# A change to a kernel

A Trainium2 kernel in raw Bass for eight cores. Each change is traced through the code before it is run; then its result is given, and at the end why.

## The inputs

From the reference program:

~~~python
kernel_name = 'mk_macaron_d2_jaxref_r8_4c7148'
~~~

The reference program's inputs, by name, type and shape, before any split over the cores:

~~~text
L0_attn_x_bld: float32 [8, 512, 128]
L0_attn_Wq: float32 [128, 16, 64]
L0_attn_Wkv_down: float32 [128, 32]
L0_attn_Wk_up: float32 [32, 16, 64]
L0_attn_Wv_up: float32 [32, 16, 64]
L0_attn_Wout: float32 [16, 64, 128]
L0_ffn_W1: float32 [128, 512]
L0_ffn_b1: float32 [512]
L0_ffn_W2: float32 [512, 128]
L0_ffn_b2: float32 [128]
L1_attn_W_attn: float32 [128, 384]
L1_attn_W_proj: float32 [128, 128]
L1_ffn_w_gate: float32 [352, 128]
L1_ffn_w_up: float32 [352, 128]
L1_ffn_w_down: float32 [128, 352]
~~~

## The kernel

This version passes the check below. Parts that the changes do not touch are left out, as marked.

~~~python
from contextlib import ExitStack
import numpy as np
import concourse.bass as bass
from concourse import mybir
F32 = mybir.dt.float32
F32R = mybir.dt.float32r
BF16 = mybir.dt.bfloat16
U32 = mybir.dt.uint32
ALU = mybir.AluOpType
ACT = mybir.ActivationFunctionType
AX = mybir.AxisListType.X
P = 128
CORES = 8
B, L, D = 1, 512, 128
T = L // P
INTER = 512
C1 = INTER // P
H = 16
G = 4
NG = H // G
LD, HD = 32, 64
HD2 = 8
# ... lines 23 to 27 left out
NEG = -1e30
ROWS = 96
UNITS = 10
PCOL = (0, 512, 1024, 896)
# ... lines 32 to 35 left out
NAT_PIECES = (((0, 3, 0),), ((0, 0, 0), (0, 2, 128)), ((1, 3, 0),), ((1, 0, 0), (1, 2, 128)),
              ((0, 1, 0), (1, 1, 256)))
MAIN_PIECES = (((0, 0, 0),), ((1, 0, 0),), ((0, 1, 0), (0, 3, 384)), ((1, 1, 0), (1, 3, 384)),
# ... lines 39 to 48 left out
        self.scale, self.inv, self.mg = scale, inv, mg
class LayerSems:
    def __init__(self, sem, i):
# ... lines 52 to 58 left out
        self.res = sem(f"l{i}_res")
# ... lines 60 to 66 left out
class AttentionSems(LayerSems):
    def __init__(self, sem, i):
        LayerSems.__init__(self, sem, i)
        self.q = sem(f"l{i}_q")
        self.qh = sem(f"l{i}_qh")
        self.ql = sem(f"l{i}_ql")
        self.nat = sem(f"l{i}_nat")
        self.mx = sem(f"l{i}_mx")
        self.ml = sem(f"l{i}_ml")
        self.mt = sem(f"l{i}_mt")
        self.mr = sem(f"l{i}_mr")
        self.main = sem(f"l{i}_main")
        self.ex = sem(f"l{i}_ex")
# ... lines 80 to 88 left out
        self.kh = sem(f"l{i}_kh")
        self.kl = sem(f"l{i}_kl")
        self.pk = sem(f"l{i}_pk")
        self.vp = sem(f"l{i}_vp")
        self.qst = [sem(f"l{i}_qst{j}") for j in range(2)] if i == 1 else None
# ... lines 94 to 106 stand in the diff
class Fp4Sems(LayerSems):
    def __init__(self, sem, i):
        LayerSems.__init__(self, sem, i)
        self.pq = sem(f"l{i}_pq")
# ... lines 111 to 118 left out
def decay_table():
# ... lines 120 to 124 left out
    for j in range(T):
        dist = np.arange(L - P * j)[None, :] - np.arange(P)[:, None]
        table[:, PCOL[j]:PCOL[j] + L - P * j] = np.where(
# ... lines 128 to 135 left out
def wait(eng, sem, count):
    if count > 0:
        eng.wait_ge(sem, count)
# ... lines 139 to 141 left out
    for _ in range(times):
# ... lines 143 to 149 left out
        last = dve.bn_stats(k.stats[:, t, :], k.x[:, t, :])
# ... lines 151 to 156 left out
        last = dve.bn_aggr(k.mv[:, t, :], k.stats[:, t, :])
# ... lines 158 to 168 left out
        last = dve.tensor_scalar(k.nrm[:, t, :], k.x[:, t, :], k.mv[:, t, 0:1],
                                 k.rstd[:, t:t + 1], ALU.subtract, ALU.mult)
# ... lines 171 to 178 left out
        last = pe.transpose(bank[:, n * P:(n + 1) * P], src[:, t, :], k.ident[:, :])
    last.then_inc(s.tr, 1)
def turned(act, k, s, a, bank):
    act.wait_ge(s.tr, a + 1)
    act.activation(k.nT[:, cols_of(a)], bank[:, 0:HT * P], ACT.Copy).then_inc(s.nT, 1)
# ... lines 184 to 190 left out
        last = pe.matmul(out, k.w1[:, c * P:(c + 1) * P], k.nT[:, cols_of(a)],
                         start=True, stop=True)
        if c % 2 == 1:
            last.then_inc(s.hp, 1)
def mlp_down(pe, k, s, a):
    pe.wait_ge(s.h, C1 * (a + 1))
    for n, t in enumerate(tiles_of(a)):
# ... lines 198 to 208 left out
def mlp_bias(pool, k, s, a):
    pool.wait_ge(s.n, a + 1)
    pool.tensor_tensor(k.x[:, half_of(a), :], k.x[:, half_of(a), :],
                       k.b2[:, :].unsqueeze(1).to_broadcast([P, HT, D]), ALU.add).then_inc(s.xb, 1)
def mlp_residual(dve, k, s, a):
    dve.wait_ge(s.y, a + 1)
    dve.wait_ge(s.xb, a + 1)
    xs = k.x[:, half_of(a), :].rearrange("p t d -> p (t d)")
    dve.scalar_tensor_tensor(xs, k.bank[5 + 2 * a][:, 0:HT * P], 0.5, xs, ALU.mult, ALU.add)\
# ... lines 218 to 224 stand in the diff
    pair, u = divmod(n - PAIR_UNITS - 1, PAIR_UNITS)
    return pair if u == 0 and 0 <= pair < 2 * NG else None
def project_at(n):
    g, u = divmod(n - 4, UNITS)
    return g + 2 if u == 0 and 0 <= g < NG - 2 else None
def group_done(n, latent, after):
    g, u = divmod(n - main_lag(latent) - (UNITS - 1) - after, UNITS)
    return g if u == 0 and 0 <= g < NG else None
def steps(latent):
# ... lines 234 to 254 stand in the diff
    lag = main_lag(latent)
    spare = Spare(k)
    free = [[], []]
    def take(*readers):
        i = spare.next
        for sem, count in free[i]:
            wait(pe, sem, count)
        free[i] = readers
        return spare.take()
# ... lines 264 to 277 stand in the diff
                if g == 0:
                    pe.wait_ge(s.kl, 1)
# ... lines 280 to 295 stand in the diff
            where, what = out[:, first:first + P], mask[:, :]
        else:
            step = diagonals[1] - first
            where = out[:, :].rearrange("p (n c) -> p n c", c=P)[:, first // P::step // P, :]
            what = mask[:, :].unsqueeze(1).to_broadcast([P, 2, P])
        return pe.matmul(where, k.ident_b[:, :], what, start=False, stop=True)
    def maxima(pair):
        out = take((s.ml, pair + 1))
        g, h = divmod(2 * pair, G)
# ... lines 305 to 338 stand in the diff
            for h in range(G):
                c = PCOL[j] + (t - j) * P
                last = row_sum(g, h, t, k.probs[:, g % 2, h, c:c + P],
                               (j, t) == (KEY_ORDER[0], 0) and (latent or g % SET == 0),
                               (j, t) == (KEY_ORDER[-1], T - 1) and g % SET == SET - 1)
# ... lines 344 to 350 stand in the diff
        for t in range(1, T):
            for h in range(G):
                last = row_sum(g, h, t, k.psum[:, g % 2, h, (t - 1) * P:t * P], False,
                               (g, t) == (SET - 1, T - 1))
        if g < NG - 2:
            last.then_inc(s.den, 1)
    def values(g, j):
        if j == KEY_ORDER[0]:
            if g < NG - 1:
                wait(pe, s.yt, g)
            else:
                pe.wait_ge(s.mx, ALL_UNITS)
            if latent:
                pe.wait_ge(s.ln, 1)
            else:
                pe.wait_ge(s.v, 1)
# ... lines 367 to 373 stand in the diff
            else:
                c = (G * g + h) * HD2
                val, pr = k.v5[:, j, c:c + 32], k.pdec
            w = L - j * P if latent else min(L - j * P, (T - 1) * P)
            parts = ((0, w, j == KEY_ORDER[0]),)
            if not latent and j == KEY_ORDER[1]:
                parts = ((0, w - P, False), (w - P, w, False))
            for c0, c1, first in parts:
                last = pe.matmul(k.bank[VALUE_BANKS[g]][h * 32:(h + 1) * 32, j * P + c0:j * P + c1], val,
                                 pr[:, g % 2, h, PCOL[j] + c0:PCOL[j] + c1],
                                 start=first, stop=(j == KEY_ORDER[-1]))
        if j == KEY_ORDER[-1]:
            last.then_inc(s.pv, 1)
    def project(g):
        out = take((s.qh, g + 1), (s.ql, g + 1))
        pe.matmul(out[:, :], k.wqk[:, g, :, :].rearrange("p c j -> p (c j)"), k.nT[:, :],
                  start=True, stop=True).then_inc(s.q, 1)
    def project_all(w, done, hi, lo):
        out = take((hi, 1), (lo, 1))
        pe.matmul(out[:, :], w[:, :], k.nT[:, :], start=True, stop=True).then_inc(done, 1)
    def latent_rows():
        out = take((s.kh, 1), (s.kl, 1))
        pe.matmul(out[0:ROWS, :], k.wkv[:, :, :].rearrange("p a c -> p (a c)"), k.nT[:, :],
                  start=True, stop=True).then_inc(s.pk, 1)
    def all_values():
        out = take((s.ln if latent else s.v, 1))
        w = LD if latent else D
        for t in range(T):
# ... lines 402 to 410 left out
        project(1)
    else:
        project_all(k.wk5, s.pk, s.kh, s.kl)
# ... lines 414 to 427 stand in the diff
        pair = maxima_at(n)
        if pair is not None:
            maxima(pair)
        for i, j in enumerate(KEY_ORDER):
            g = group_done(n, latent, VALUES_AFTER[not latent] + 2 * i)
# ... lines 433 to 437 left out
        for i, j in enumerate(KEY_ORDER):
# ... lines 439 to 441 left out
        if n == ALL_UNITS + lag - 2:
            sums(NG - 1, KEY_ORDER[0])
        if n == ALL_UNITS + lag - 1 and latent:
            sums_of_tiles(NG - 2)
        if n == ALL_UNITS + SPREAD_AFTER:
            pe.wait_ge(s.mx, ALL_UNITS)
            pe.wait_ge(s.ml, 2 * NG)
            for a in HALVES:
                att_spread(pe, k, s, 0, a)
        if n < lag:
            warm(pe, k, 3, WARM["natural"])
    if latent:
        values(NG - 1, KEY_ORDER[0])
    for j in KEY_ORDER[1:]:
        sums(NG - 1, j)
    if not latent:
        for g in range(NG - 1):
            for i, j in enumerate(KEY_ORDER):
                if UNITS * g + lag + UNITS - 1 + VALUES_AFTER[1] + 2 * i >= ALL_UNITS + lag:
                    values(g, j)
        values(NG - 1, KEY_ORDER[0])
# ... lines 463 to 469 stand in the diff
    return range(SET * which, SET * (which + 1))
def att_spread(pe, k, s, which, a):
    pe.wait_ge(s.rd, which + 1)
    if which == 1:
        pe.wait_ge(s.yt, NG - 1)
    out = k.bank[SPREAD_BANKS[which][a]]
    for n, g in enumerate(groups_of(which)):
        for m, t in enumerate(tiles_of(a)):
# ... lines 478 to 490 left out
def att_tail_tensor(pe, k, s, latent, after_half):
    pe.wait_ge(s.ex, ALL_UNITS)
# ... lines 493 to 502 left out
def att_scalar(act, k, s, latent, after_values=None):
    lag = main_lag(latent)
    spare = Spare(k)
    def maxima(pair):
        bank = spare.take()
        act.wait_ge(s.mt, pair + 1)
        wait(act, s.mst[pair % 2], 32 * (pair // 2))
        act.activation(k.mrow[:, 0, pair % 2, :], bank[0:2 * T, 0:P], ACT.Copy).then_inc(s.mr, 1)
    def exps(n):
        g, u = divmod(n, UNITS)
        if u == 0:
            wait(act, s.den, g - 1)
            if latent:
                wait(act, s.ps, 3 * (g - 1))
                wait(act, s.pv, g - 1)
            else:
                wait(act, s.dc, g - 1)
                wait(act, s.dd, g - 1)
        act.wait_ge(s.main, n + 1)
# ... lines 522 to 528 stand in the diff
            act.activation(k.probs[:, g % 2, head, PCOL[j]:PCOL[j] + 512], src[:, :], ACT.Exp)\
               .then_inc(s.ex, 1)
    def project(g):
        bank = spare.take()
        act.wait_ge(s.q, g + 1)
        wait(act, s.qst[g % 2], 48 * (g // 2))
        act.activation(k.qpair[:, 2 * (g % 2), :], bank[:, :], ACT.Copy).then_inc(s.qh, 1)
    def project_all(i, done, hi):
# ... lines 537 to 548 stand in the diff
        act.activation(k.kst[0:ROWS, 0, :], bank[0:ROWS, :], ACT.Copy).then_inc(s.kh, 1)
    def all_values():
        bank = spare.take()
        act.wait_ge(s.vp, 1)
        if latent:
            act.activation(k.latn[:, :, :].rearrange("p t c -> p (t c)"),
                           bank[:, 0:T * LD], ACT.Copy).then_inc(s.ln, 1)
        else:
            act.activation(k.v5[:, :, 0:D], bank[:, :].rearrange("p (t c) -> p t c", t=T),
                           ACT.Copy).then_inc(s.v, 1)
    def weighted(g):
        act.wait_ge(s.pv, g + 1)
        act.activation(k.yT[:, g, :], k.bank[VALUE_BANKS[g]][:, :], ACT.Copy).then_inc(s.yt, 1)
# ... lines 562 to 567 left out
    else:
        project_all(0, s.pk, s.kh)
        project_all(2, s.q, s.qh)
    all_values()
# ... lines 572 to 580 stand in the diff
            exps(n - lag)
        g = project_at(n) if latent else None
        if g is not None:
            project(g)
        pair = maxima_at(n)
        if pair is not None:
            maxima(pair)
        g = group_done(n, latent, VALUES_AFTER[not latent] + 2 * T)
# ... lines 589 to 594 left out
def att_vector(dve, k, s, latent):
    spare = Spare(k)
    def top(n):
        g, u = divmod(n, UNITS)
        dve.wait_ge(s.nat, n + 1)
# ... lines 600 to 606 stand in the diff
                src[:, 0:len(pieces) * w].rearrange("p (h c) -> p h c", c=w), AX, ALU.max, negate=True)
        else:
            for h, i, c in pieces:
                last = dve.tensor_reduce(k.nmax[:, g % 2, j + h, i:i + 1], src[:, c:c + (i + 1) * P],
                                         AX, ALU.max, negate=True)
        last.then_inc(s.mx, 1)
    def low_maxima(pair):
        bank = spare.take()
        dve.wait_ge(s.mr, pair + 1)
        wait(dve, s.mst[pair % 2], 32 * (pair // 2))
        dve.tensor_tensor(k.mrow[:, 1, pair % 2, :], bank[0:2 * T, 0:P],
                          k.mrow[:, 0, pair % 2, :].bitcast(F32), ALU.subtract).then_inc(s.ml, 1)
    def project(g):
        bank = spare.take()
        dve.wait_ge(s.qh, g + 1)
        wait(dve, s.qst[g % 2], 48 * (g // 2))
        c = 2 * (g % 2)
        dve.tensor_tensor(k.qpair[:, c + 1, :], bank[:, :], k.qpair[:, c, :].bitcast(F32),
                          ALU.subtract).then_inc(s.ql, 1)
    def project_all(i, hi, lo):
        bank = spare.take()
        dve.wait_ge(hi, 1)
        dve.tensor_tensor(k.split[:, i + 1, :], bank[:, :], k.split[:, i, :].bitcast(F32),
                          ALU.subtract).then_inc(lo, 1)
    def latent_rows():
        bank = spare.take()
        dve.wait_ge(s.kh, 1)
        lo = k.kst[64:96, 0, :]
        dve.tensor_tensor(lo, bank[64:96, :], lo.bitcast(F32), ALU.subtract).then_inc(s.kl, 1)
    def decays(pair):
        g, heads = pair // 2, DVE_DECAYS[pair // 2]
        own = [h for h in heads if h // 2 == pair % 2]
        if own:
            decay(dve, k, s, g, own, s.dd if own[-1] == heads[-1] else None, PARTS)
    lag = main_lag(latent)
    if latent:
        project(0)
        latent_rows()
        project(1)
    else:
# ... lines 647 to 652 stand in the diff
        g = project_at(n - 1) if latent else None
        if g is not None:
            project(g)
        pair = maxima_at(n - 1)
        if pair is not None:
            low_maxima(pair)
        if not latent:
            pair, u = divmod(n - lag - PAIR_UNITS - DECAY_AFTER, PAIR_UNITS)
# ... lines 661 to 665 left out
        for pair in (2 * NG - 2, 2 * NG - 1):
            decays(pair)
INVERSE_AT = 38
def att_inverse(dve, k, s, latent, which):
    dve.wait_ge(s.den, SET if which == 0 else NG - 1 if latent else NG)
    if which == 0:
        dve.wait_ge(k.row_masks, 1)
# ... lines 673 to 680 left out
    dve.scalar_tensor_tensor(k.rparts[:, :], k.rhigh[:, :].bitcast(F32), k.minus_low[:, :],
                             k.rden[:, :], ALU.mult, ALU.add).then_inc(s.rd, 1)
def att_normalise(dve, k, s, which):
    dve.wait_ge(s.yt, SET * (which + 1))
    for a in HALVES:
        dve.wait_ge(s.bc, 2 * which + a + 1)
        y = k.yT[:, SET * which:SET * (which + 1), cols_of(a)]
        dve.tensor_tensor(y, y, k.bank[SPREAD_BANKS[which][a]][:, :].rearrange("p (g c) -> p g c", g=SET),
                          ALU.mult).then_inc(s.yn, 1)
def att_residual(dve, k, s, a):
    dve.wait_ge(s.out, a + 1)
    xs = k.x[:, half_of(a), :].rearrange("p t d -> p (t d)")
    dve.tensor_tensor(xs, k.bank[2 + a][:, 0:HT * P], xs, ALU.add).then_inc(s.res, 1)
def decay(eng, k, s, g, heads, done, pieces):
    wait(eng, s.pv, g - 1)
    for pair in sorted({h // 2 for h in heads}):
        for c0, c1 in pieces:
            eng.wait_ge(s.ex, UNITS * g + PAIR_UNITS * pair + PIECE_UNITS[c1])
            for h in heads:
                if h // 2 == pair:
                    last = eng.tensor_tensor(k.pdec[:, g % 2, h, c0:c1], k.probs[:, g % 2, h, c0:c1],
                                             k.decay[:, c0:c1], ALU.mult)
# ... lines 703 to 729 stand in the diff
        pool.wait_ge(s.ps, n + 1)
        pool.tensor_tensor(out[:, :, P:], out[:, :, P:], p[:, :, PCOL[2]:PCOL[2] + 2 * P], ALU.add)\
            .then_inc(s.ps, 1)
        pool.wait_ge(s.ps, n + 2)
# ... lines 734 to 747 stand in the diff
    def copies(g):
        c, heads = 2 * (g % 2), slice(G * g, G * g + G)
        def high(r):
            sp.wait_ge(s.qh, g + 1)
            sp.dma_start(k.stack[r:r + LD, heads, :].bitcast(F32), k.qpair[:, c, :].bitcast(F32))\
              .then_inc(s.qst[g % 2], 16)
        def low():
            sp.wait_ge(s.ql, g + 1)
            sp.dma_start(k.stack[LD:2 * LD, heads, :].bitcast(F32), k.qpair[:, c + 1, :].bitcast(F32))\
              .then_inc(s.qst[g % 2], 16)
        return high, low
    def rows(pair):
        heads = slice(2 * pair, 2 * pair + 2)
        att_sync_maxima(sp, k, s, pair, [k.stack[ROWS + r:ROWS + r + 1, heads, :] for r in range(2)])
    for g in range(2):
        high, low = copies(g)
        high(0)
        high(2 * LD)
        low()
    (high2, low2), (high3, low3) = copies(2), copies(3)
    rows(0)
    high2(0)
    high2(2 * LD)
    rows(1)
    low2()
    rows(2)
    high3(0)
    high3(2 * LD)
    rows(3)
    low3()
    for pair in range(4, 2 * NG):
        rows(pair)
def att_sync_maxima(sp, k, s, pair, rows):
    for r, ready in enumerate((s.mr, s.ml)):
        sp.wait_ge(ready, pair + 1)
        sp.dma_start(rows[r].bitcast(F32), k.mrow[:, r, pair % 2, :].bitcast(F32))\
# ... lines 784 to 803 stand in the diff
def unit_h(a):
    return 2 + a
UNIT_BLOCKS = (HT * D // BLK,) * 2 + (HT * FI // BLK,) * 2
# ... lines 807 to 823 left out
def fp4_gate_up(pe, k, s, a, before):
    pe.wait_ge(s.nT, a + 1)
    wait(pe, s.hm, HT * a)
    if a == 0:
        pe.wait_ge(before.res, 2)
# ... lines 829 to 833 left out
def fp4_turn_product(pe, k, s, a):
    ready = rounded(pe, s, unit_h(a))
    wait(pe, s.hT, HT * a)
# ... lines 837 to 851 left out
def fp4_gate(act, k, s, a):
    wait(act, s.hm, HT * a)
# ... lines 854 to 856 left out
def fp4_copy_product(act, k, s, a):
    wait(act, s.dn, a)
    for n in range(HT):
        bank = k.bank[4 + n]
        act.wait_ge(s.ht, HT * a + n + 1)
        act.activation(k.hqT[0:FR, n, FT - 1, :], bank[0:FR, (FT - 1) * P:FT * P], ACT.Copy)
        act.activation(k.hqT[:, n, 0:FT - 1, :].rearrange("p c t -> p (c t)"),
                       bank[:, 0:(FT - 1) * P], ACT.Copy).then_inc(s.hT, 1)
def fp4_quantise(dve, s, unit, ready, src, xn, q, out):
# ... lines 866 to 877 left out
    for h, i in tiles:
        dve.wait_ge(s.dq, n + (h + 3))
        dve.reciprocal(q.inv[:, i], q.scale[:, i]).then_inc(s.dq, 1)
# ... lines 881 to 917 left out
def fp4_residual(dve, k, s, a):
    dve.wait_ge(s.dn, a + 1)
    xs = k.x[:, half_of(a), :].rearrange("p t d -> p (t d)")
    dve.scalar_tensor_tensor(xs, k.bank[7 - a][:, 0:HT * P], 0.5, xs, ALU.mult, ALU.add)\
       .then_inc(s.res, 1)
def fp4_round(pool, s, unit, xn, q, out):
# ... lines 924 to 929 left out
    pool.tensor_tensor(out[:, i, :], xn[:, i, :],
                       q.scale[:, i].unsqueeze(2).to_broadcast([P, i.stop, BLK]), ALU.mult)\
# ... lines 932 to 937 left out
def build(nc, a):
    ctx = ExitStack()
    with ctx:
        k = Buffers()
        def sb(name, shape, dt=F32):
            return ctx.enter_context(nc.sbuf_tensor(name, shape, dt))
        def sem(name):
            return ctx.enter_context(nc.semaphore(name))
        k.bank = [ctx.enter_context(nc.psum_tensor(f"bank{i}", [P, 512], F32)) for i in range(8)]
        k.x = sb("x", [P, T, D])
        k.ident = sb("ident", [P, P])
        k.ident_b = sb("ident_b", [P, P], BF16)
        k.mask_q = sb("mask_q", [P, P], BF16)
# ... lines 951 to 957 stand in the diff
        k.b2 = sb("b2", [P, D])
        k.wkv = sb("wkv", [P, 3, LD])
        k.wqk = sb("wqk", [P, NG, LD, G])
        k.wvo = sb("wvo", [P, NG, D])
        k.dsel = sb("dsel", [P, T * NG, LD])
        k.bsel = sb("bsel", [P, T * NG, P], F32R)
        k.wq5 = sb("wq5", [P, P])
# ... lines 965 to 971 stand in the diff
        k.stats = sb("stats", [P, T, 6])
        k.mv = sb("mv", [P, T, 2])
        k.ve = sb("ve", [P, T])
# ... lines 975 to 981 stand in the diff
        k.latn = sb("latn", [P, T, LD])
        k.v5 = sb("v5", [P, T, D + 32 - HD2])
# ... lines 984 to 992 stand in the diff
        k.rparts = sb("rparts", [P, P], F32R)
        k.minus_low = sb("minus_low", [P, 1])
        low = sb("low", [P, G, T * NG])
        k.gate_act = sb("gate_act", [P, 2])
        k.probs = sb("probs", [P, 2, G, PW])
        k.arena = sb("arena", [P, 2 * G * PW])
        k.pdec = k.arena[:, :].rearrange("p (a h c) -> p a h c", a=2, h=G)
        k.psum = k.arena[:, 2048:2048 + 2 * G * 3 * P].rearrange("p (a h c) -> p a h c", a=2, h=G)
# ... lines 1001 to 1016 left out
        k.xq = cut(T, D)
        def quant_buffers(n):
            nb = n // BLK
            return Quant(scale=cut(nb), inv=cut(nb), mg=cut(n).rearrange("p (n c) -> p n c", c=BLK))
# ... lines 1021 to 1023 left out
        flat = k.probs[:, :, :, :].rearrange("p a h c -> p (a h c)")
        cut = cutter(flat)
        wout = cut(H // 2, D)
        wqT, wkT, wvT = cut(H // 2, P), cut(H // 2, LD), cut(H // 2, LD)
        bsel_raw = cut(T * NG, P)
# ... lines 1029 to 1032 left out
        v, w_n = (w.rearrange("p (n c) -> p n c", c=BLK) for w in (w4, wn))
        on_blocks = [P, WCOLS // BLK, BLK]
        kinds = (MlpSems, AttentionSems, MlpSems, Fp4Sems, AttentionSems, Fp4Sems)
        S = [kinds[i](sem, i) for i in range(len(kinds))]
# ... lines 1037 to 1044 stand in the diff
        k.loaded, k.row_masks, k.ld_rest, k.act_w = (ld_x0, ld_x1), row_masks, ld_rest, act_w
        block = ctx.enter_context(nc.Block())
        x_dram = a["L0_attn_x_bld"].rearrange("b (t p) d -> p (b t) d", p=P)
        out_dram = a["out"].rearrange("b (t p) d -> p (b t) d", p=P)
        def load(eng, dst, src, done):
            eng.dma_start(dst, src).then_inc(done, 16)
        @block.sync
        def _(sp):
            load(sp, k.x[:, half_of(0), :], x_dram[:, half_of(0), :], ld_x0)
            load(sp, k.x[:, half_of(1), :], x_dram[:, half_of(1), :], ld_x1)
            load(sp, k.w1[:, :], a["L0_ffn_W1"], ld_mlp)
            sp.dma_start(k.b1[:, :], a["L0_ffn_b1"].rearrange("(c p) -> p c", p=P),
                         allow_slow_non_contiguous=True).then_inc(ld_mlp, 16)
            load(sp, k.w2[:, :, :], a["L0_ffn_W2"].rearrange("(c p) n -> p c n", p=P), ld_mlp)
            load(sp, k.b2[:, :], a["L0_ffn_b2"].rearrange("(o n) -> o n", o=1).to_broadcast([P, D]),
                 ld_mlp)
            for i in range(3):
                load(sp, k.wkv[:, i, :], a["L0_attn_Wkv_down"], ld_rest)
            sp.wait_ge(zeroed, 1)
            gate = w4[:, 0:FT * P].rearrange("p (c n) -> p c n", c=FT)
            up = w4[:, FT * P:2 * FT * P].rearrange("p (c n) -> p c n", c=FT)
            for w, n in ((gate, "L1_ffn_w_gate"), (up, "L1_ffn_w_up")):
                load(sp, w[:, 0:FT - 1, :], a[n][0:(FT - 1) * P, :].rearrange("(c p) n -> p c n", p=P),
                     ld_w4)
                load(sp, w[0:FR, FT - 1, :], a[n][(FT - 1) * P:FI, :], ld_w4)
            load(sp, w4[:, 2 * FT * P:], a["L1_ffn_w_down"], ld_w4)
            load(sp, wattn[:, :], a["L1_attn_W_attn"], ld_l4)
            load(sp, k.wv5[:, :], a["L1_attn_W_attn"][:, 2 * D:], ld_l4)
            load(sp, k.decay[:, :], a["decay"], ld_l4)
            sp.wait_ge(zeroed, 2)
            for h in range(H):
# ... lines 1076 to 1086 stand in the diff
                sp.dma_start(out_dram[:, half_of(h), :], k.x[:, half_of(h), :]).then_inc(stored, 16)
            sp.wait_ge(stored, 32)
        @block.gpsimd
        def _(pool):
            pool.memset(k.half_neg[:, :], -0.5)
            pool.memset(k.ident[:, :], 0.0).then_inc(by_pool, 1)
            pool.wait_ge(by_pool, 1)
            pool.affine_select(out=k.ident[:, :], in_=k.ident[:, :], compare_op=ALU.not_equal, fill=1.0,
                               base=0, pattern=[[-1, P]], channel_multiplier=1).then_inc(made, 1)
            pool.memset(w4, 0.0).then_inc(zeroed, 1)
# ... lines 1097 to 1099 left out
            pool.tensor_scalar(k.b2[:, :], k.b2[:, :], 0.5, 1.0, ALU.mult, ALU.mult)\
                .then_inc(by_pool, 1)
            pool.wait_ge(by_pool, 2)
            for h in HALVES:
                mlp_bias(pool, k, S[0], h)
            pool.memset(k.wp5[:, :, :], 0.0).then_inc(zeroed, 1)
            pool.memset(k.ident_b[:, :], 0.0)
            pool.memset(k.mask_q[:, :], 0.0)
            pool.memset(k.mask_k[:, :], 0.0)
# ... lines 1109 to 1115 stand in the diff
                pool.affine_select(out=k.ident_b[:, :], in_=k.ident_b[:, :], compare_op=ALU.not_equal,
                                   fill=1.0, base=0, pattern=[[-1, P]], channel_multiplier=1)\
                    .then_inc(picked, 1)
                pool.affine_select(out=k.mask_q[:, :], in_=k.mask_q[:, :], compare_op=ALU.is_ge,
                                   fill=NEG, base=0, pattern=[[-1, P]], channel_multiplier=1)\
                    .then_inc(picked, 1)
                pool.affine_select(out=k.mask_k[:, :], in_=k.mask_k[:, :], compare_op=ALU.is_ge,
                                   fill=NEG, base=0, pattern=[[1, P]], channel_multiplier=-1)\
                    .then_inc(picked, 1)
                pool.affine_select(out=low[:, :, :], in_=low[:, :, :], compare_op=ALU.not_equal, fill=-1.0,
                                   base=-T * NG, pattern=[[-32, G], [-1, T * NG]], channel_multiplier=1)\
                    .then_inc(picked, 1)
                ln_rstd(pool, k, S[1], 0)
                for part in range(2):
                    own = k.dsel[:, :, part * T * NG:(part + 1) * T * NG]
                    pool.affine_select(out=own, in_=own, compare_op=ALU.not_equal, fill=1.0, base=0,
                                       pattern=[[1, T * NG], [-1, T * NG]], channel_multiplier=0)\
                        .then_inc(picked, 1)
                ln_rstd(pool, k, S[1], 1)
                sel = bsel_raw[:, :, :].rearrange("p g (h c) -> p g h c", h=G)
                for part in range(2):
                    if part == 1:
                        pool.wait_ge(picked, 7)
                    pool.affine_select(out=sel, in_=sel, compare_op=ALU.not_equal, fill=1.0,
                                       base=-T * NG * part,
                                       pattern=[[-1, T * NG], [-32, G], [0, LD]], channel_multiplier=1)\
# ... lines 1142 to 1162 stand in the diff
            pool.tensor_tensor(wn, wn, wmg, ALU.subtract).then_inc(w4q, 1)
            pool.wait_ge(w4q, 2)
            pool.tensor_tensor(v, w_n, wscale.unsqueeze(2).to_broadcast(on_blocks), ALU.mult)\
# ... lines 1166 to 1184 left out
        def _(act):
# ... lines 1186 to 1191 left out
            act.wait_ge(made, 1)
# ... lines 1193 to 1195 left out
            def score_weights(odd):
                act.wait_ge(pe_w, odd + 1)
                act.activation(
# ... lines 1199 to 1201 left out
                    ACT.Copy, scale=float(HD) ** -0.5)
# ... lines 1203 to 1208 left out
            act.activation(k.wvo[:, :, :].rearrange("p g d -> p (g d)"), k.bank[0][:, :], ACT.Copy)\
               .then_inc(act_w, 1)
            def selector():
                act.wait_ge(picked, 8)
                act.activation(k.bsel[:, :, :], bsel_raw[:, :, :], ACT.Copy)
            att_scalar(act, k, S[1], True, selector)
            act.wait_ge(ld_l4, 16 * (3 + H))
# ... lines 1216 to 1218 left out
            act.wait_ge(w4t, 1)
            for i in range(2):
                act.activation(k.wgu[:, i, :], k.bank[i][:, 0:FI], ACT.Copy)
# ... lines 1222 to 1227 stand in the diff
                                      wattn[:, c + LD:c + D].rearrange("p (g r) -> p g r", g=NG - 1),
                                      ACT.Copy, scale=scale)
            last.then_inc(act_w, 1)
# ... lines 1231 to 1236 left out
            act.activation(k.gate_act[:, 0:1], k.half_neg[:, 0:1], ACT.Silu)
            gated(S[3])
            act.activation(k.gate_act[:, 0:1], k.half_neg[:, 0:1], ACT.Exp)
            att_scalar(act, k, S[4], False)
            act.activation(k.gate_act[:, 0:1], k.half_neg[:, 0:1], ACT.Silu)
            gated(S[5])
        @block.vector
        def _(dve):
# ... lines 1245 to 1249 left out
            def scale_weights():
                dve.wait_ge(ld_w4, 80)
                link(dve.tensor_reduce(wscale, v, AX, ALU.max, apply_absolute_value=True))
                link(dve.tensor_scalar(wscale, wscale, 1.0 / 6.0, 1e-12, ALU.mult, ALU.max))
                link(dve.reciprocal(winv, wscale))
                link(dve.tensor_scalar(winv, winv, TIES_DOWN, None, ALU.mult))
            def magnify_weights():
                link(dve.tensor_tensor(w_n, v, winv.unsqueeze(2).to_broadcast(on_blocks), ALU.mult))
                link(dve.tensor_scalar(wmg.bitcast(U32), wn.bitcast(U32), 0x7F800000, None,
                                       ALU.bitwise_and))
                dve.tensor_scalar(wmg, wmg, 1.0, MAGIC, ALU.max, ALU.mult).then_inc(w_scaled, 1)
            def low_rows():
                dve.wait_ge(picked, 4)
# ... lines 1263 to 1271 stand in the diff
                for h in HALVES:
                    fp4_product(dve, k, s, h)
                for h in HALVES:
# ... lines 1275 to 1313 left out
        def _(pe):
            pe.wait_ge(made, 1)
            warm(pe, k, 0, WARM["start"])
            def score_weights(odd):
                rows = slice(odd * HD, (odd + 1) * HD)
# ... lines 1319 to 1333 left out
            for h in range(H):
                rows = slice((h % 2) * HD, (h % 2 + 1) * HD)
# ... lines 1336 to 1342 left out
            pe.wait_ge(picked, 6)
# ... lines 1344 to 1363 left out
            def gated(s, before, last):
# ... lines 1365 to 1371 left out
                for h in HALVES:
                    if h == 1:
                        pe.wait_ge(s.sg, 2 * HT)
                        warm(pe, k, 0, WARM["second"])
                    fp4_turn_product(pe, k, s, h)
                    fp4_down(pe, k, s, h)
            gated(S[3], S[2], False)
            warm(pe, k, 2, WARM["norm"])
# ... lines 1380 to 1386 stand in the diff
_WEIGHTS = ['L0_attn_Wq', 'L0_attn_Wkv_down', 'L0_attn_Wk_up', 'L0_attn_Wv_up',
            'L0_attn_Wout', 'L0_ffn_W1', 'L0_ffn_b1', 'L0_ffn_W2', 'L0_ffn_b2', 'L1_attn_W_attn',
            'L1_attn_W_proj', 'L1_ffn_w_gate', 'L1_ffn_w_up', 'L1_ffn_w_down']
def rows_of_head_pairs(name, w):
# ... lines 1391 to 1393 left out
    return w.reshape(w.shape[0], H // 2, 2 * HD).transpose(2, 1, 0)
def kernel(**inputs):
# ... lines 1396 to 1401 left out
    aps["L0_attn_x_bld"] = nc.dram_tensor("in_x", (B, L, D), F32, kind="ExternalInput").ap()
# ... lines 1403 to 1413 left out
~~~

## The check

Each version is built for the chip and then run in the instruction-level simulator with its race detector on. The run must end, and the outputs must be finite and agree with the reference within bounds. A version can fail by a data race, a semaphore race, a deadlock, NaN or inf, wrong values, a read of memory that it has not written, or a refusal by the build. The simulator fills memory that was never written with NaN and refuses most reads of bytes that still belong to an earlier tile.

## Change 1, to the kernel above

~~~diff
--- before.py
+++ after.py
@@ -94,13 +94,10 @@
         self.mst = [sem(f"l{i}_mst{j}") for j in range(2)]
         if i == 1:
             self.ps = sem(f"l{i}_ps")
-            self.mk = sem(f"l{i}_mk")
             self.ln = sem(f"l{i}_ln")
         else:
             self.kin = [sem(f"l{i}_kin{j}") for j in range(2)]
             self.qin = [sem(f"l{i}_qin{j}") for j in range(2)]
-            self.kz = sem(f"l{i}_kz")
-            self.kzp = sem(f"l{i}_kzp")
             self.dc = sem(f"l{i}_dc")
             self.dd = sem(f"l{i}_dd")
             self.v = sem(f"l{i}_v")
@@ -218,7 +215,8 @@
        .then_inc(s.res, 1)
 ALL_UNITS = NG * UNITS
 PAIR_UNITS = UNITS // 2
-PAIR_ROWS = 4
+TERMS = 4
+MAX_ROW = TERMS - 1
 def main_lag(latent):
     return 11 if latent else 13
 def maxima_at(n):
@@ -234,21 +232,21 @@
     return range(ALL_UNITS + main_lag(latent))
 class Spare:
     def __init__(self, k):
-        self.k, self.next = k, 0
+        self.k, self.next, self.step = k, 0, 1
     def take(self):
         i = self.next
-        self.next = 1 - i
+        self.next = (i + self.step) % 2
         return self.k.bank[6 + i]
+    def hold(self):
+        self.next, self.step = 1, 0
 VALUE_BANKS = (4,) * (NG - 1) + (1,)
-VALUES_AFTER = (3, 5)
+VALUES_AFTER = (2, 5)
 TILE_SUMS_AFTER = 10
 SUMS_AFTER = (-2, 1, 3, 3)
 KEY_ORDER = (0, 1, 3, 2)
 KEYS_DONE = (7, 9, 10, 9)
-PAIR_KEYS_DONE = (2, 4, 5, 4)
 DVE_DECAYS = ((3,), (3,), (1, 3), (2, 3))
 DECAY_AFTER = 2
-ACT_MASKS = 2
 def att_turn(pe, k, s, a):
     turn(pe, k, s, a, k.bank[4 + a], k.nrm, lambda n: pe.wait_ge(s.n, a + 1))
 def att_tensor(pe, k, s, latent):
@@ -264,14 +262,13 @@
     def queries(rows, g, j, c0, n):
         if latent:
             return k.stack[0:rows, G * g + j, c0:c0 + n]
-        return k.qpair[0:rows, g, c0:c0 + n]
+        return k.qpair[32 * j:32 * j + 32, g, c0:c0 + n]
     def keys(rows, g, j, c0, n):
         if latent:
             return k.kst[0:rows, 0, c0:c0 + n]
-        return k.stack[0:rows, G * g + j, c0:c0 + n]
-    def natural(n):
+        return k.kst[32 * j:32 * j + 32, g, c0:c0 + n]
+    def natural(n, mask=True):
         g, u = divmod(n, UNITS)
-        out = k.bank[u % 2]
         if u == 0:
             if latent:
                 pe.wait_ge(s.qst[g % 2], 48 * (g // 2 + 1))
@@ -280,16 +277,29 @@
                     pe.wait_ge(k.act_w, 1)
             else:
                 pe.wait_ge(s.qin[g > 0], 16 * 3)
-                pe.wait_ge(s.kz, g + 1)
-                pe.wait_ge(s.kzp, g + 1)
+                pe.wait_ge(s.kin[g > 0], 16 * 3)
         wait(pe, s.mx, n - 1)
-        pieces = NAT_PIECES[u % 5]
-        for h, i, c in pieces:
+        for h, i, c in NAT_PIECES[u % 5]:
             j = 2 * (u // 5) + h
             w = (i + 1) * P
-            pe.matmul(out[:, c:c + w], queries(ROWS, g, j, i * P, P), keys(ROWS, g, j, 0, w),
-                      start=(h, i, c) == pieces[0], stop=False)
-        forbid(out, [c + i * P for _, i, c in pieces], k.mask_q).then_inc(s.nat, 1)
+            bank, c, first = place(u, h, c, u % 2, 7)
+            pe.matmul(bank[:, c:c + w], queries(ROWS, g, j, i * P, P), keys(ROWS, g, j, 0, w),
+                      start=first, stop=False)
+        if mask:
+            natural_mask(n)
+    def place(u, h, c, bank, second):
+        if not latent and u % 5 == 4 and h == 1:
+            return k.bank[second], 0, True
+        return k.bank[bank], c, h == 0 and c == 0 or u % 5 != 4 and c == 0
+    def natural_mask(n):
+        u = n % UNITS
+        masked(u, [(h, c, i * P) for h, i, c in NAT_PIECES[u % 5]], u % 2, 7, k.mask_q).then_inc(s.nat, 1)
+    def masked(u, pieces, bank, second, mask):
+        if not latent and u % 5 == 4:
+            for out, (_, _, d) in zip((k.bank[bank], k.bank[second]), pieces):
+                last = forbid(out, [d], mask)
+            return last
+        return forbid(k.bank[bank], [c + d for _, c, d in pieces], mask)
     def forbid(out, diagonals, mask):
         first = diagonals[0]
         if len(diagonals) == 1:
@@ -305,34 +315,27 @@
         pe.wait_ge(s.mx, PAIR_UNITS * (pair + 1))
         pe.transpose(out[0:2 * T, 0:P], k.nmax[:, g % 2, h:h + 2, :].rearrange("p h t -> p (h t)"),
                      k.ident[:, :]).then_inc(s.mt, 1)
-    def main(n):
+    def main(n, mask=True):
         g, u = divmod(n, UNITS)
-        out = k.bank[2 + u % 2]
         if u % PAIR_UNITS == 0:
             pe.wait_ge(s.mst[u // PAIR_UNITS], 32 * (g + 1))
         wait(pe, s.ex, n - 1)
-        pieces = MAIN_PIECES[u % 5]
-        for h, j, c in pieces:
+        for h, j, c in MAIN_PIECES[u % 5]:
             w = L - j * P
             head = 2 * (u // 5) + h
-            key_rows = ROWS + 2 if latent else ROWS + PAIR_ROWS * (1 + u // PAIR_UNITS)
-            last = pe.matmul(out[:, c:c + w], keys(key_rows, g, head, j * P, P),
-                             queries(key_rows, g, head, j * P, w),
-                             start=(h, j, c) == pieces[0], stop=latent and (h, j, c) == pieces[-1])
-        if latent:
-            last.then_inc(s.main, 1)
-            return
-        forbid(out, [c for _, _, c in MAIN_PIECES[u % 5]], k.mask_k).then_inc(s.main, 1)
+            bank, c, first = place(u, h, c, 2 + u % 2, 6)
+            pe.matmul(bank[:, c:c + w], keys(ROWS + 2, g, head, j * P, P),
+                      queries(ROWS + 2, g, head, j * P, w), start=first, stop=False)
+        if mask:
+            main_mask(n)
+    def main_mask(n):
+        u = n % UNITS
+        masked(u, [(h, c, 0) for h, _, c in MAIN_PIECES[u % 5]], 2 + u % 2, 6, k.mask_k).then_inc(s.main, 1)
     def row_sum(g, h, t, src, first, last):
         return pe.matmul(k.bank[5][h * 32:(h + 1) * 32, 0:P], k.dsel[:, t * NG + g, :], src,
                          start=first, stop=last)
-    def keys_masked(g, j):
-        pe.wait_ge(s.mk, 2 * T * g + T + KEY_ORDER.index(j) + 1)
     def sums(g, j):
-        if latent:
-            keys_masked(g, j)
-        else:
-            pe.wait_ge(s.ex, UNITS * g + KEYS_DONE[j])
+        pe.wait_ge(s.ex, UNITS * g + KEYS_DONE[j])
         if g >= SET and j == KEY_ORDER[0]:
             pe.wait_ge(s.dsb, 1)
         for t in range(j, T):
@@ -344,7 +347,7 @@
         if j == KEY_ORDER[-1]:
             last.then_inc(s.den, 1)
     def sums_of_tiles(g):
-        keys_masked(g, KEY_ORDER[-1])
+        pe.wait_ge(s.ex, UNITS * (g + 1))
         for h in range(G):
             row_sum(g, h, 0, k.probs[:, g % 2, h, 0:P], g == 0, False)
         pe.wait_ge(s.ps, 3 * (g + 1))
@@ -367,7 +370,7 @@
                 pe.wait_ge(s.dc, g + 1)
                 pe.wait_ge(s.dd, g + 1)
         if latent:
-            keys_masked(g, j)
+            pe.wait_ge(s.ex, UNITS * g + KEYS_DONE[j])
         for h in range(G):
             if latent:
                 val, pr = k.latn[:, j, :], k.probs
@@ -414,14 +417,19 @@
         project_all(k.wq5, s.q, s.qh, s.ql)
     if not latent:
         all_values()
+        spare.hold()
     warm(pe, k, 3, WARM["rows"][latent])
     for n in steps(latent):
+        together = not latent and lag <= n < ALL_UNITS
         if n < ALL_UNITS:
-            natural(n)
+            natural(n, mask=not together)
         if latent and n == 1:
             all_values()
         if n >= lag:
-            main(n - lag)
+            main(n - lag, mask=not together)
+        if together:
+            natural_mask(n)
+            main_mask(n - lag)
         g = project_at(n) if latent else None
         if g is not None:
             project(g)
@@ -463,7 +471,7 @@
     for j in KEY_ORDER[1:]:
         values(NG - 1, j)
 SET = 2
-SPREAD_BANKS = ((6, 7), (0, 4))
+SPREAD_BANKS = ((0, 7), (6, 4))
 SPREAD_AFTER = 6
 TINY = 1e-30
 def groups_of(which):
@@ -522,7 +530,11 @@
         src = k.bank[2 + u % 2]
         h, j, _ = MAIN_PIECES[u % 5][0]
         head = 2 * (u // 5) + h
-        if j == 2:
+        if j == 2 and not latent:
+            for h, bank in enumerate((src, k.bank[6])):
+                last = act.activation(k.probs[:, g % 2, head + h, PCOL[2]:], bank[:, 0:2 * P], ACT.Exp)
+            last.then_inc(s.ex, 1)
+        elif j == 2:
             act.activation(k.probs[:, g % 2, head:head + 2, PCOL[2]:],
                            src[:, :].rearrange("p (h c) -> p h c", h=2), ACT.Exp).then_inc(s.ex, 1)
         else:
@@ -537,12 +549,6 @@
         bank = spare.take()
         act.wait_ge(done, 1)
         act.activation(k.split[:, i, :], bank[:, :], ACT.Copy).then_inc(hi, 1)
-    def mask_keys(g):
-        act.wait_ge(s.kin[g > 0], 16 * 3)
-        for j in range(ACT_MASKS):
-            last = act.activation(k.stack[0:ROWS, G * g + j, :], k.kst[0:ROWS, g, :].bitcast(F32),
-                                  ACT.Copy, scale=k.hmask[0:ROWS, j:j + 1])
-        last.then_inc(s.kz, 1)
     def latent_rows():
         bank = spare.take()
         act.wait_ge(s.pk, 1)
@@ -572,9 +578,7 @@
     if after_values is not None:
         after_values()
     if not latent:
-        act.wait_ge(k.row_masks, 2)
-        for g in range(NG):
-            mask_keys(g)
+        spare.hold()
     copied = 0
     for n in steps(latent):
         if n >= lag:
@@ -600,7 +604,11 @@
         src = k.bank[u % 2]
         j = 2 * (u // 5)
         pieces = NAT_PIECES[u % 5]
-        if len({i for _, i, _ in pieces}) == 1:
+        if not latent and u % 5 == 4:
+            for (h, i, _), bank in zip(pieces, (src, k.bank[7])):
+                last = dve.tensor_reduce(k.nmax[:, g % 2, j + h, i:i + 1], bank[:, 0:(i + 1) * P],
+                                         AX, ALU.max, negate=True)
+        elif len({i for _, i, _ in pieces}) == 1:
             w = (pieces[0][1] + 1) * P
             last = dve.tensor_reduce(
                 k.nmax[:, g % 2, j + pieces[0][0]:j + pieces[-1][0] + 1, pieces[0][1]],
@@ -647,6 +655,8 @@
         project_all(0, s.kh, s.kl)
         project_all(2, s.qh, s.ql)
     spare.take()
+    if not latent:
+        spare.hold()
     for n in steps(latent):
         if n < ALL_UNITS:
             top(n)
@@ -703,27 +713,10 @@
     if done is not None:
         last.then_inc(done, 1)
 def att_gpsimd(pool, k, s, latent):
-    def mask_keys(g):
-        if g == 0:
-            pool.wait_ge(k.row_masks, 2)
-        pool.wait_ge(s.kin[g > 0], 16 * 3)
-        pool.tensor_tensor(k.gate_pool[:, g:g + 1], k.half_neg[:, 0:1], k.half_neg[:, 1:2],
-                           ALU.mult)
-        for j in range(ACT_MASKS, G):
-            last = pool.tensor_scalar(k.stack[0:ROWS, G * g + j, :],
-                                      k.kst[0:ROWS, g, :].bitcast(F32),
-                                      k.hmask[0:ROWS, j:j + 1], 1.0, ALU.mult, ALU.mult)
-        last.then_inc(s.kzp, 1)
-    def mask_keys_after(g, pair):
-        for j in KEY_ORDER:
-            diagonal = k.probs[:, g % 2, 2 * pair:2 * pair + 2, PCOL[j]:PCOL[j] + P]
-            pool.wait_ge(s.ex, UNITS * g + PAIR_UNITS * pair + PAIR_KEYS_DONE[j])
-            pool.affine_select(out=diagonal, in_=diagonal, compare_op=ALU.is_ge, fill=0.0, base=0,
-                               pattern=[[0, 2], [1, P]], channel_multiplier=-1).then_inc(s.mk, 1)
     def sum_tiles(g):
         n = 3 * g
         p, out = k.probs[:, g % 2, :, :], k.psum[:, g % 2, :, :]
-        pool.wait_ge(s.mk, 2 * T * (g + 1))
+        pool.wait_ge(s.ex, UNITS * (g + 1))
         wait(pool, s.den, g - 1)
         pool.tensor_tensor(out, p[:, :, P:L], p[:, :, PCOL[1]:PCOL[1] + 3 * P], ALU.add)\
             .then_inc(s.ps, 1)
@@ -734,14 +727,9 @@
         pool.tensor_tensor(out[:, :, 2 * P:], out[:, :, 2 * P:], p[:, :, PCOL[3]:PCOL[3] + P],
                            ALU.add).then_inc(s.ps, 1)
     if latent:
-        for g in range(NG):
-            for pair in range(2):
-                mask_keys_after(g, pair)
-            if g < NG - 1:
-                sum_tiles(g)
+        for g in range(NG - 1):
+            sum_tiles(g)
     else:
-        for g in range(NG):
-            mask_keys(g)
         for g in range(NG):
             decay(pool, k, s, g, [h for h in range(G) if h not in DVE_DECAYS[g]], s.dc, DECAYED)
 def att_sync(sp, k, s):
@@ -784,20 +772,20 @@
           .then_inc(s.mst[pair % 2], 16)
 def att_sync_all(sp, k, s):
     for part, groups in enumerate((slice(0, 1), slice(1, NG))):
-        for dst, i, high_rows, low_row, hi, lo, done in (
-                (k.kst, 0, (0, 32), 64, s.kh, s.kl, s.kin[part]),
-                (k.qpair, 2, (0, 64), 32, s.qh, s.ql, s.qin[part])):
+        for dst, i, high_terms, low_term, hi, lo, done in (
+                (k.kst, 0, (0, 1), 2, s.kh, s.kl, s.kin[part]),
+                (k.qpair, 2, (0, 2), 1, s.qh, s.ql, s.qin[part])):
             src = k.split[LD:P] if part else k.split[0:LD]
             sp.wait_ge(hi, 1)
-            for r in high_rows:
-                sp.dma_start(dst[r:r + LD, groups, :].bitcast(F32), src[:, i, :].bitcast(F32))\
+            for r in high_terms:
+                sp.dma_start(dst[r:P:TERMS, groups, :].bitcast(F32), src[:, i, :].bitcast(F32))\
                   .then_inc(done, 16)
             sp.wait_ge(lo, 1)
-            sp.dma_start(dst[low_row:low_row + LD, groups, :].bitcast(F32), src[:, i + 1, :].bitcast(F32))\
+            sp.dma_start(dst[low_term:P:TERMS, groups, :].bitcast(F32), src[:, i + 1, :].bitcast(F32))\
               .then_inc(done, 16)
     for pair in range(2 * NG):
-        r = ROWS + PAIR_ROWS * (pair % 2)
-        att_sync_maxima(sp, k, s, pair, [k.qpair[r + 2 * low:r + 2 * low + 2, pair // 2, :]
+        first = 64 * (pair % 2) + MAX_ROW
+        att_sync_maxima(sp, k, s, pair, [k.qpair[first + TERMS * low:first + TERMS * low + 33:32, pair // 2, :]
                                          for low in range(2)])
 def unit_x(a):
     return a
@@ -951,7 +939,6 @@
         k.mask_k = sb("mask_k", [P, P], BF16)
         k.half_neg = sb("half_neg", [P, T])
         k.gate_dve = sb("gate_dve", [P, 1])
-        k.gate_pool = sb("gate_pool", [P, NG])
         k.w1 = sb("w1", [P, INTER])
         k.w2 = sb("w2", [P, C1, D])
         k.b1 = sb("b1", [P, C1])
@@ -965,7 +952,7 @@
         k.wk5 = sb("wk5", [P, P])
         k.wv5 = sb("wv5", [P, D])
         k.wp5 = sb("wp5", [P, NG, D])
-        k.hmask = sb("hmask", [P, G])
+        k.max_keys = sb("max_keys", [P, 1])
         k.wgu = sb("wgu", [P, 2, FI])
         k.wdn = sb("wdn", [P, FT, D])
         k.decay = sb("decay", [P, PW])
@@ -975,7 +962,7 @@
         k.rstd = sb("rstd", [P, T])
         k.nrm = sb("nrm", [P, T, D])
         k.nT = sb("nT", [P, L])
-        k.stack = sb("stack", [ROWS + 2 * G, H, L], F32R)
+        k.stack = sb("stack", [ROWS + 2, H, L], F32R)
         k.qpair = sb("qpair", [P, 4, L], F32R)
         k.kst = sb("kst", [P, NG, L], F32R)
         k.split = sb("split", [P, 4, L], F32R)
@@ -984,9 +971,8 @@
         k.nmax = sb("nmax", [P, 2, G, T])
         k.mrow = sb("mrow", [2 * T, 2, 2, P], F32R)
         k.yT = sb("yT", [P, NG, L])
-        pat = sb("pat", [2 * G, G, L])
         wattn = sb("wattn", [P, 3 * D])
-        hm4 = sb("hm4", [P, 4, G])
+        own_rows = sb("own_rows", [P, G, 2])
         k.den_sb = sb("den_sb", [P, P])
         k.rden = sb("rden", [P, P])
         k.rhigh = sb("rhigh", [P, P], F32R)
@@ -1037,8 +1023,8 @@
         k.x_ready = [None] + [s.res for s in S[:-1]]
         ld_x0, ld_x1, ld_mlp, ld_qk, ld_att, ld_rest, ld_w4, ld_l4 = (
             sem(n) for n in ("ld_x0", "ld_x1", "ld_mlp", "ld_qk", "ld_att", "ld_rest", "ld_w4", "ld_l4"))
-        zeroed, made, picked, by_pool, placed, row_masks = (
-            sem(n) for n in ("zeroed", "made", "picked", "by_pool", "placed", "row_masks"))
+        zeroed, made, picked, by_pool, row_masks = (
+            sem(n) for n in ("zeroed", "made", "picked", "by_pool", "row_masks"))
         pe_w, act_w, dve_w, w_scaled, w4q, w4t = (
             sem(n) for n in ("pe_w", "act_w", "dve_w", "w_scaled", "w4q", "w4t"))
         stored = sem("stored")
@@ -1076,11 +1062,6 @@
                 load(sp, k.wp5[(h % G) * 32:(h % G) * 32 + HD2, h // G, :],
                      a["L1_attn_W_proj"][h * HD2:(h + 1) * HD2, :], ld_l4)
             att_sync(sp, k, S[1])
-            sp.wait_ge(S[1].res, 2)
-            sp.wait_ge(made, 2)
-            for g in range(NG):
-                sp.dma_start(k.stack[ROWS:ROWS + 2 * G, G * g:G * g + G, :].bitcast(F32),
-                             pat[:, :, :]).then_inc(placed, 16)
             att_sync_all(sp, k, S[4])
             for h in HALVES:
                 sp.wait_ge(S[-1].res, h + 1)
@@ -1109,7 +1090,7 @@
             pool.memset(bsel_raw[:, :, :], 0.0)
             pool.memset(low[:, :, :], 0.0)
             pool.memset(k.dsel[:, :, :], 0.0)
-            pool.memset(hm4[:, :, :], 1.0)
+            pool.memset(own_rows[:, :, :], 0.0)
             pool.memset(k.kst[:, 0, :].bitcast(F32), 1.0).then_inc(zeroed, 1)
             pool.wait_ge(zeroed, 3)
             def selectors():
@@ -1142,21 +1123,9 @@
                         .then_inc(picked, 1)
             selectors()
             pool.memset(k.v5[:, :, :], 0.0)
-            pool.affine_select(out=hm4[:, :, :], in_=hm4[:, :, :], compare_op=ALU.is_ge, fill=0.0, base=0,
-                               pattern=[[-32, 4], [-HD2, G]], channel_multiplier=1)\
-                .then_inc(by_pool, 1)
-            pool.wait_ge(by_pool, 3)
-            pool.affine_select(out=hm4[:, :, :], in_=hm4[:, :, :], compare_op=ALU.is_ge, fill=0.0,
-                               base=HD2 - 1, pattern=[[32, 4], [HD2, G]], channel_multiplier=-1)\
-                .then_inc(by_pool, 1)
-            pool.memset(pat[:, :, :], 0.0).then_inc(by_pool, 1)
-            for part in range(2):
-                pool.wait_ge(by_pool, 5 + part)
-                heads = pat[:, :, :].rearrange("p (a h) c -> p a h c", a=2)
-                pool.affine_select(out=heads, in_=heads,
-                                   compare_op=ALU.not_equal, fill=1.0, base=-2 * part,
-                                   pattern=[[-PAIR_ROWS, 2], [-1, 2], [0, L]], channel_multiplier=1)\
-                    .then_inc(by_pool if part == 0 else made, 1)
+            pool.affine_select(out=own_rows[:, :, :], in_=own_rows[:, :, :], compare_op=ALU.not_equal,
+                               fill=-2.0, base=-MAX_ROW, pattern=[[-32, G], [-TERMS, 2]],
+                               channel_multiplier=1).then_inc(by_pool, 1)
             pool.wait_ge(w_scaled, 1)
             pool.tensor_tensor(wn, wn, wmg, ALU.add).then_inc(w4q, 1)
             pool.wait_ge(w4q, 1)
@@ -1222,6 +1191,13 @@
             act.activation(k.wdn[0:FR, FT - 1, :], k.bank[4][0:FR, (FT - 1) * P:FT * P], ACT.Copy)
             act.activation(k.wdn[:, 0:FT - 1, :].rearrange("p c n -> p (c n)"),
                            k.bank[4][:, 0:(FT - 1) * P], ACT.Copy).then_inc(act_w, 1)
+            act.wait_ge(row_masks, 2)
+            for j in range(2):
+                act.wait_ge(S[1].qst[j], 48 * 2)
+            every = k.half_neg[:, 0:1].to_broadcast([P, NG * L])
+            act.activation(k.kst[:, :, :].rearrange("p g n -> p (g n)"), every, ACT.Copy,
+                           scale=k.max_keys[:, 0:1])
+            act.activation(k.qpair[:, :, :].rearrange("p g n -> p (g n)"), every, ACT.Copy, scale=0.0)
             for w, c, scale in ((k.wq5, 0, float(HD2) ** -0.5), (k.wk5, D, 1.0)):
                 act.activation(w[:, 0:LD], wattn[:, c:c + LD], ACT.Copy, scale=scale)
                 last = act.activation(w[:, LD:].rearrange("p (r g) -> p g r", g=NG - 1),
@@ -1263,9 +1239,9 @@
                 dve.tensor_reduce(k.minus_low[:, :], low[:, :, :].rearrange("p h i -> p (h i)"), AX, ALU.min)\
                    .then_inc(row_masks, 1)
             def head_rows():
-                dve.wait_ge(by_pool, 4)
-                dve.tensor_reduce(k.hmask[:, :], hm4[:, :, :].rearrange("p a h -> p h a"), AX, ALU.max)\
-                   .then_inc(row_masks, 1)
+                dve.wait_ge(by_pool, 3)
+                dve.tensor_reduce(k.max_keys[:, :], own_rows[:, :, :].rearrange("p a l -> p (a l)"), AX,
+                                  ALU.min).then_inc(row_masks, 1)
             def gated(s, after):
                 layer_norm(dve, k, s, 1)
                 fp4_scale_x(dve, k, s, 1)
@@ -1380,7 +1356,6 @@
             for h in HALVES:
                 att_turn(pe, k, S[4], h)
             pe.wait_ge(act_w, 3)
-            pe.wait_ge(placed, 64)
             att_tensor(pe, k, S[4], False)
             att_tail_tensor(pe, k, S[4], False, lambda: None)
             gated(S[5], S[4], True)
~~~

### Trace

1. Hunks in order.
 - Semaphores `mk`, `kz`, `kzp` go. `PAIR_ROWS` becomes `TERMS = 4`, `MAX_ROW = 3`.
 - `Spare` gains `step` and `hold()`. `VALUES_AFTER[0]` goes from 3 to 2.
 - `queries`/`keys` in the second attention use 32-row blocks of `qpair` and `kst`.
 - `natural`/`main` get `place`, `masked` and separate mask functions. Banks 7 and 6 hold a second head's piece when `u % 5 == 4`.
 - The latent `main` is masked by `mask_k`. `sums`, `values` and `sum_tiles` wait on `s.ex`.
 - `spare.hold()` is called on PE, ACT and DVE. `SPREAD_BANKS` becomes `((0, 7), (6, 4))`.
 - ACT `exps` and DVE `top` read the second bank. The Pool masking goes.
 - `att_sync_all` writes partitions with step 4. `pat`, `hm4`, `hmask`, `gate_pool` and `placed` go. `own_rows` and `max_keys` come, and ACT initialises `kst` and `qpair`.

2. Start flags from `place`. Main `u%5 == 2` has pieces `(0,1,0),(0,3,384)`: first is True at c 0 and False at 384. For u%5 = 3 with h = 1, `u % 5 != 4 and c == 0` gives True, then False. Natural u%5 = 4 in latent has `(0,1,0)` True and `(1,1,256)` False. In the second attention the h = 1 piece returns `k.bank[second], 0, True`. Each bank is opened once per unit.

3. Mask columns. Natural u%5 = 1 gives diagonals 0 and 128 + 256 = 384, so the slice `0::3` gives blocks 0 and 3. Latent u%5 = 4 gives 128 and 384, slice `1::2`, blocks 1 and 3. In the second attention each bank gets `forbid(out, [128])` for natural and `[0]` for main. `mask_k` keeps f - p >= 0, the condition the removed `affine_select` used. PE's `picked` wait of 6 covers `mask_k`, the third pick. The latent consumers therefore see zeros straight from Exp, and their `s.ex` waits at `KEYS_DONE` suffice.

4. Are row tiles a problem? Heads j now sit at rows 32j, and the Trainium skill's PSUM page says TensorE writes from different row tiles to one bank collide. The only units mixing two heads have u%5 = 4, and they use two banks. The mask matmul spans all 128 rows.

5. Max-key rows. `own_rows` starts at 0 and is filled with -2 where p = 3 + 32a + 4l. The minimum over (a, l) gives -2 at partitions 3, 7, 35, 39 and so on. Times -0.5 this gives 1. `head_rows` waits `by_pool` 3: ident, b2, `own_rows`, so the count agrees. Sync writes maxima to 64*(pair%2) + 3 + 4*low, in steps of 32, which match those rows. Term DMAs cover `r:P:4`, 32 partitions from 32 source rows for group 0. ACT's initialisation precedes the kh and qh increments that gate those DMAs, on the same queue. The old `qpair` reads are covered by `s.qst[j]` at 96. `kst` row blocks therefore have a writer before the first read.

6. What happens to spare banks after `hold()`? `self.next, self.step = 1, 0`, so `take` returns bank 7 every time. All three engines call hold before the step loop, so they agree. Thus `maxima(pair)` transposes into `k.bank[7][0:8, 0:128]`. Natural's second head at u%5 = 4 also writes `k.bank[7]`, columns 0:256, with all 128 partitions. The question is what orders these two uses in both directions.

7. Natural before maxima: n = 4 writes bank 7, `top(4)` reads it and raises mx to 5, and `maxima(0)` waits `PAIR_UNITS * 1` = 5. This direction closes.

8. Maxima before the next natural. `maxima_at(n)` takes n - 6, so pair 0 is at n = 6. PE at n = 6 runs natural(6), then `maxima(0)`, raising mt to 1. ACT waits mt 1, copies bank 7 rows 0:8 and raises mr. DVE calls `low_maxima` with `maxima_at(n - 1)`, so pair 0 falls in DVE step 7, after `top(7)`. It waits mr 1 and reads `bank[0:2 * T, 0:P]` of bank 7, raising ml.

9. PE then runs natural(7) with mx >= 6, natural(8) with mx >= 7, and natural(9) with `wait(pe, s.mx, n - 1)` = 8. Unit 9 has u%5 = 4, so its second piece writes bank 7. mx = 8 is reached by `top(7)`, since top(n) brings mx to n + 1. On DVE `low_maxima(0)` comes after `top(7)` and before `top(8)`. The wait needed is mx >= 9 or ml >= 1, and natural has neither. ml is waited on only through `take`, whose next call is `maxima(1)` at n = 11, and natural does not use `take`.

10. Can another PE wait between n = 6 and 9 close it? `main` starts at n = 13. `project_at` is latent only. `group_done` for n = 9 is negative, so the left-out value and sum branches have no group to run. `warm` is called on bank 3; its body is left out, but its arguments carry no attention semaphore. ACT's copy is unordered against natural(9) too: mr is waited on by DVE and Sync only, and Sync's chain returns to PE through `mst` at `main(0)`, n = 13. Could `top(7)` itself imply the ACT copy? It waits nat 8 and nothing from ACT.

11. Middle and late trips: pair p transposes at n = 6 + 5p, low_maxima follows top(7 + 5p), and natural(9 + 5p) waits mx >= 8 + 5p. For p = 2, natural(19) waits 18, and `low_maxima(2)` follows `top(17)`, which gives exactly 18. `main(5)` at n = 18 waits `mst[1]` at 32, which is pair 1, not pair 2. The gap of one repeats up to unit 39.

12. Bank 6 by contrast: main's second piece at units 4, 9, 14 is released by `wait(pe, s.ex, n - 1)` five units later, and nothing else takes bank 6 in the loop. The set-0 spread in bank 7 waits mx 40 and ml 8, so it closes.

13. The forecast: the rest holds, but natural(9) writes bank 7 while the ACT copy and the DVE subtraction of pair 0's transposed maxima may still read the same columns and partitions. Nothing orders them, and the PSUM page makes a PE write beside such a read in one bank and quadrant an error. A data race on bank 7 is expected first; wrong maxima would be only its consequence.

Verdict before the run: it fails with a data race (chance of passing: 8 in 100).

### Result

The version failed with a data race.

~~~text
PsumBankConflict: PSUM bank conflict (core 0): PE WRITE(bank7) and the earlier Activation READ(bank7) both use PSUM bank 7, partitions 0-31, and nothing orders them: the earlier instruction is Activation instruction #122 and engine PE is only synchronized with Activation instructions through #120.
Prior Instruction I-630 : ACT Activation wait:S[l4_mt]>=1 out=[dt.float32r@mrow_set:[[512, 8], [1, 128]]] in=[dt.float32@bank7_set:[[512, 8], [1, 128]], 0, 1, 0] func=ActivationFunctionType.Copy  update:S[l4_mr]++1
Current Instruction I-2501 :  PE Matmult out=[dt.float32@bank7_set:[[512, 128], [1, 256]]] in=[dt.float32r@kst_set+196608:[[2048, 32], [1, 256]], dt.float32r@qpair_set+196736:[[2048, 32], [1, 128]]] start_tensor_calc=True stop_tensor_calc=False tile_size=(32, 128) tile_position=(96, 0) 
~~~

## Trying a fix

Steps 8 to 11 found this. Activation #122, waiting `l4_mt` 1, is the copy of pair 0's maxima; the PE matmul at tile (96, 0) is head 3's piece of `natural(9)`. Waiting `s.ml` at `n // 5` covers that copy, through `s.mr`, and the DVE subtraction.

~~~diff
--- before.py
+++ after.py
@@ -280,4 +280,6 @@
                 pe.wait_ge(s.kin[g > 0], 16 * 3)
         wait(pe, s.mx, n - 1)
+        if not latent and u % 5 == 4:
+            wait(pe, s.ml, n // 5)
         for h, i, c in NAT_PIECES[u % 5]:
             j = 2 * (u // 5) + h
~~~

At units 9, 14 up to 39 the count is 1 to 7, exactly the pairs already transposed; unit 4 waits for nothing. `low_maxima(p)` follows `top(7 + 5p)`, which needs only masks issued before `natural(9 + 5p)`, so no cycle appears. ACT's copy needs main units already issued too. The remaining risk is a later fault in the new row layout or in the left-out lines, which the first race hid. Chance of passing: 85 in 100.

The patched version passed the check.

The run confirms that the added `s.ml` wait orders both readers of bank 7 before the next natural write; the patched version was not run on a chip. It cures the fault and adds no wait at unit 4. It stands before both pieces of the unit, though only the second writes bank 7. Calling `low_maxima(pair)` before `top(n)` in DVE's step would be another place, since mx 8 would then cover both reads; that version was not run.

## Why change 1 failed

The deciding rule is that a wait orders only what comes before the increment it counts: mx 8 comes from `top(7)`, which stands before `low_maxima(0)` on DVE and waits for nothing from ACT. Before the change natural units used only `k.bank[u % 2]`, and within the attention the scratch banks were rewritten through `take`, or by the spreads; the first spread comes after its own waits for `s.mx` and `s.ml`. The Trainium skill's PSUM page says that a TensorE write meeting a ScalarE read in one bank and quadrant raises `PSUM_COLLISION`, with wrong data read.

The trace in hindsight. Steps 8 and 9 decided it: `low_maxima(0)` falls after `top(7)`, and `natural(9)` waits only mx 8. The message confirms the ACT half; the DVE half was not reported, though the same ml wait orders it.

Step 9 overstates in "ml is waited on only through `take`": PE also has `pe.wait_ge(s.ml, 2 * NG)` at step 46, and Sync waits ml in `att_sync_maxima`. Neither reaches PE before unit 9, so the finding stands. The counts in step 11 recompute: unit 19 waits 18, pair 2 follows `top(17)`, and the last gap is unit 39.

Step 10 rested partly on the left-out body of `warm`. The pass of the patched version supports steps 2 to 5 in the simulator only.

To carry over. When a change fixes a rotating PSUM scratch buffer to one bank and gives that bank a second writer, check that the new write is ordered after every reader of the scratch, by a wait of its own or through a chain of waits. A neighbouring count one increment too early does not give that order.
